# A change to a kernel

A Trainium2 kernel in raw Bass. Each change is traced through the code before it is run; then its result is given, and at the end why.

## The inputs

From the reference program:

~~~python
kernel_name = 'mk_adaln_ffn_d2_seqx_r4_2b4a86'
~~~

The reference program's inputs, by name, type and shape:

~~~text
x: float32 [2, 1024, 256]
fside_16xSxS_0: float32 [16, 1024, 1024]
cond_64: float32 [2, 64]
mask_BxS_bk0: bool [2, 1024]
L0_cond_g_in: float32 [256]
L0_cond_null_attn_bias: float32 [16]
L0_cond_Wq: float32 [256, 1024]
L0_cond_Wkv: float32 [256, 128]
L0_cond_Wo: float32 [1024, 256]
L0_cond_g_out: float32 [256]
L0_ffn_norm_weight: float32 [256]
L0_ffn_router_weight: float32 [16, 256]
L0_ffn_router_bias: float32 [16]
L0_ffn_fc1_weight: float32 [16, 1024, 256]
L0_ffn_fc1_bias: float32 [16, 1024]
L0_ffn_fc2_weight: float32 [16, 256, 1024]
L0_ffn_fc2_bias: float32 [16, 256]
L1_cond_wt: float32 [8, 256]
L1_cond_wg: float32 [8, 64]
L1_cond_w_gate: float32 [8, 256, 128]
L1_cond_w_up: float32 [8, 256, 128]
L1_cond_w_down: float32 [8, 128, 256]
L1_cond_sw_gate: float32 [256, 256]
L1_cond_sw_up: float32 [256, 256]
L1_cond_sw_down: float32 [256, 256]
L1_ffn_w_router: float32 [256, 8]
L1_ffn_w1: float32 [8, 256, 1024]
L1_ffn_b1: float32 [8, 1024]
L1_ffn_w2: float32 [8, 1024, 256]
L1_ffn_b2: float32 [8, 256]
~~~

## The kernel

This version passes the check below. Parts that the changes do not touch are left out, as marked.

~~~python
from contextlib import ExitStack
import concourse.bass as bass
from concourse import mybir
P = 128
F32 = mybir.dt.float32
I32 = mybir.dt.int32
U32 = mybir.dt.uint32
U8 = mybir.dt.uint8
F32R = mybir.dt.float32r
HIGH = -4096
ALU = mybir.AluOpType
ACT = mybir.ActivationFunctionType
AX = mybir.AxisListType.X
ds = bass.ds
B, N, D = 2, 1024, 256
KD = D // P
T = B * N // P
QT = N // P
H, DH = 16, 64
E0, F0 = 16, 1024
FC = F0 // P
# ... lines 22 to 31 left out
HT = T // HALVES
# ... lines 33 to 38 left out
EPS = 1e-5
# ... lines 40 to 44 left out
def bcast(ap, n):
    return ap.unsqueeze(2).to_broadcast([ap.shape[0], ap.shape[1], n])
def repeat(ap, n):
    return ap.unsqueeze(1).to_broadcast([ap.shape[0], n, ap.shape[1]])
def done(n):
    return n + 1
def moe_kernel(nc, x, bias, cond, condT, mask, g_in, null_bias, wq, wkv, wo, g_out, norm_w, rw, rb,
               w1, b1, w2, b2, wt, wg, wgate, wup, wdown, wdownT, wr, v1, c1, v2, c2, out, upto="end"):
    with ExitStack() as ctx:
        def sem(name):
            return ctx.enter_context(nc.semaphore(name))
        def sb(name, shape, dt=F32, into=ctx):
            return into.enter_context(nc.sbuf_tensor(name, shape, dt))
# ... lines 58 to 61 left out
        def ps(name, shape, into):
            return into.enter_context(nc.psum_tensor(name, shape, F32))
# ... lines 64 to 66 left out
        acc0 = dram("acc0", (B * N, D + 1))
# ... lines 68 to 72 left out
        ones = sb("ones", [P, P])
# ... lines 74 to 81 left out
        w_in = [sem(f"w_in{u}") for u in range(RING)]
        consts_done = sem("consts_done")
        x_in = sem("x_in")
# ... lines 85 to 87 left out
        def load_expert_at(eng, w1t, w2t, e, u):
            eng.dma_start(w1_sb[:, u], w1t[ds(e, 1)].rearrange("a (k p) f -> p (a k) f", p=P)).then_inc(w_in[u], 16)
            eng.dma_start(w2_sb[:, u], w2t[ds(e, 1)].rearrange("a (c p) d -> p (a c) d", p=P)).then_inc(w_in[u], 16)
# ... lines 91 to 104 left out
        lg_all = sb("lg", [P, T + 1, E0], into=mid)
        LT_all = sb("LT", [E0, B * N + P], into=mid)
        lg, LT = lg_all[:, 0:T], LT_all[:, 0:B * N]
        wq_in, wo_in = sem("wq_in"), sem("wo_in")
        att = ctx.enter_context(ExitStack())
        xnT = sb("xnT", [P, KD, B * N], into=att)
        kT = sb("kT", [P, B * N], into=att)
        v_sb = sb("v_sb", [P, T, DH], into=att)
        hide = sb("hide", [P, B * N], into=att)
        window = sb("window", [P, 2 * N - P], into=att)
        wq_sb = sb("wq_sb", [P, KD, H * DH], into=att)
        wo_sb = sb("wo_sb", [P, FC, D], into=att)
        wk2 = sb("wk2", [P, KD, 2, DH], into=att)
# ... lines 118 to 125 stand in the diff
        blockseq = sb("blockseq", [1, B, QT], into=att)
        anylive = sb("anylive", [1, B, QT], into=att)
        startf = sb("startf", [1, B], into=att)
        start = sb("start", [1, B], I32, into=att)
        zrow = sb("zrow", [P, D + 1], into=att)
        go_b = sb("go_b", [P, D], into=att)
        nw_b = sb("nw_b", [P, D], into=att)
        rw_sb = sb("rw_sb", [P, KD, E0], into=att)
# ... lines 134 to 140 stand in the diff
                sp.dma_start(mask8[:], mask.partition_broadcast(P)).then_inc(mask_in, 16)
                sp.dma_start(x_sb[:], x.rearrange("b (t p) d -> p (b t) d", p=P)).then_inc(x_in, 16)
# ... lines 143 to 149 stand in the diff
                sp.dma_start(rw_sb[:], rw).then_inc(att_in, 16)
                sp.dma_start(rb_b[:], rb.partition_broadcast(P)).then_inc(att_in, 16)
                sp.dma_start(go_b[:], g_out.partition_broadcast(P)).then_inc(att_in, 16)
# ... lines 153 to 165 stand in the diff
                pool.wait_ge(pool_step, 1)
                pool.affine_select(out=ident[:], in_=ident[:], compare_op=ALU.not_equal, fill=1.0, base=0,
                                   pattern=[[-1, P]], channel_multiplier=1).then_inc(consts_done, 1)
                pool.memset(ones[:], 1.0).then_inc(consts_done, 1)
                pool.memset(window[:], 0.0).then_inc(pool_step, 1)
                pool.wait_ge(pool_step, 2)
                pool.affine_select(out=window[:], in_=window[:], compare_op=ALU.is_ge, fill=HIDE, base=N - P,
                                   pattern=[[-1, 2 * N - P]], channel_multiplier=1).then_inc(pool_step, 1)
            @block.vector
            def _(dve):
                dve.wait_ge(mask_in, 16)
                dve.tensor_reduce(anylive[:], mask8[0:1, :].rearrange("p (b t k) -> p b t k", b=B, k=P),
                                  AX, ALU.max).then_inc(mask_step, 1)
# ... lines 179 to 182 left out
                dve.tensor_reduce(startf[:], anylive[:], AX, ALU.min).then_inc(mask_step, 1)
                dve.wait_ge(mask_step, 3)
                dve.tensor_scalar(start[:], startf[:], float(QT), None, ALU.add).then_inc(mask_step, 1)
                dve.tensor_scalar(hide[:], mask8[:], 1.0, -HIDE, ALU.subtract, ALU.mult).then_inc(mask_step, 1)
                dve.wait_ge(mask_step, 5)
        def live_tiles(eng, name, on_tile, on_keys=None, after=None):
            nq, nk = eng.alloc_register(name + "_nq"), eng.alloc_register(name + "_nk")
            eng.reg_mov(nq, 0)
            eng.reg_mov(nk, 0)
            with eng.Fori(0, B) as b:
                first = eng.value_load(start[0:1, ds(b, 1)], min_val=0, max_val=QT)
                with eng.If(first < QT):
                    with eng.Fori(first, QT) as qt:
                        if on_tile:
                            on_tile(b, qt, eng.snap(nq))
                        if on_keys:
                            with eng.Fori(first, qt + 1) as kt:
                                on_keys(b, qt, kt, eng.snap(nq), eng.snap(nk))
                                eng.reg_add(nk, nk, 1)
                        if after:
                            after(b, qt, eng.snap(nq), eng.snap(nk))
                        eng.reg_add(nq, nq, 1)
            return nq
        with ExitStack() as ph:
            xrow = sb("xrow", [P, D], into=ph)
# ... lines 208 to 215 stand in the diff
            sc = sb("sc", [P, H, P], into=ph)
            PT = sb("PT", [P, 2, 4, P], into=ph)
            O = sb("O", [P, H, DH], into=ph)
            OT = sb("OT", [P, FC, P], into=ph)
            qT = sb("qT", [P, FC, P], into=ph)
            kblk = sb("kblk", [P, P], into=ph)
            vblk = sb("vblk", [P, DH], into=ph)
            comb = sb("comb", [P, P], into=ph)
            st = sb("st", [P, 8, H], into=ph)
            MAX, LEN, TMAX, NEG, DIF, ALPHA, RS, RL = range(8)
            yr = sb("yr", [P, D], into=ph)
# ... lines 227 to 233 stand in the diff
            pO = ps("pO", [P, 2, 512], ph)
# ... lines 235 to 249 stand in the diff
                return tile.rearrange("p (a i r) k -> p a r i k", a=2, r=2)[:, g // 2, g % 2]
            def heads(g):
                return [8 * (g // 2) + g % 2 + 2 * i for i in range(4)]
            def keys_values_sp(sp):
# ... lines 254 to 259 stand in the diff
                    pool.tensor_copy(xnT[:, :, ds(b * N + qt * P, P)], xcol[:]).then_inc(xn_kept, 1)
                return live_tiles(pool, "pool_kv", tile)
            def keys_values_dve(dve):
                steps = [0]
                def link(ins):
                    steps[0] += 1
# ... lines 266 to 268 left out
                def tile_stats(b, qt, n):
                    t = b * QT + qt
                    dve.bn_stats(stats[:, ds(t, 1)].rearrange("p a s -> p (a s)"),
                                 x_sb[:, ds(t, 1)].rearrange("p a d -> p (a d)")).then_inc(stats_done, 1)
                tiles = live_tiles(dve, "dve_stats", tile_stats)
                dve.wait_ge(stats_done, done(dve.snap(tiles)))
                finish_moments(dve, link)
                link(dve.tensor_scalar(mom[:, TMP], mom[:, VAR], EPS, None, ALU.add))
                dve.wait_ge(rooted, 1)
                link(dve.reciprocal(mom[:, RSTD], mom[:, TMQ]))
                def tile(b, qt, n):
                    t = b * QT + qt
                    dve.wait_ge(xn_t, done(n))
                    dve.tensor_scalar(xrow[:], x_sb[:, ds(t, 1)].rearrange("p a d -> p (a d)"),
# ... lines 283 to 288 stand in the diff
                dve.wait_ge(unseen_kept, 1)
            def keys_values_act(act):
                act.wait_ge(att_in, 16 * ATT_LOADS)
                act.activation(nv2[:], repeat(nv[:], 2), ACT.Copy).then_inc(nv2_ready, 1)
                act.wait_ge(nv2_turned, 1)
# ... lines 294 to 302 stand in the diff
                    for k in range(KD):
                        act.activation(xcol[:, k], pt[:, k * P:(k + 1) * P], ACT.Copy, scale=gcol[:, k:k + 1]).then_inc(xn_col, 1)
                    act.wait_ge(kv_done, n + 1)
                    act.activation(kT[:, ds(b * N + qt * P, P)], pk[:, 0:P], ACT.Copy).then_inc(kv_kept, 1)
                    act.activation(v_sb[:, ds(b * QT + qt, 1)].rearrange("p a d -> p (a d)"), pv[:, 0:DH],
                                   ACT.Copy).then_inc(kv_kept, 1)
                live_tiles(act, "act_kv", tile)
            def keys_values_pe(pe):
                pe.wait_ge(consts_done, 3)
                pe.wait_ge(att_in, 16 * ATT_LOADS)
                pe.wait_ge(nv2_ready, 1)
                pe.transpose(pn[:, 0:P], nv2[:].rearrange("p a d -> p (a d)"), ident[:]).then_inc(nv2_turned, 1)
                pe.wait_ge(nv2_kept, 1)
# ... lines 316 to 318 left out
                ins.then_inc(unseen_done, 1)
                def tile(b, qt, n):
                    pe.wait_ge(xn_row, n + 1)
                    for k in range(KD):
                        ins = pe.transpose(pt[:, k * P:(k + 1) * P], xrow[:, k * P:(k + 1) * P], ident[:])
# ... lines 324 to 327 left out
                    pe.wait_ge(kv_kept, done(2 * n))
                    for k in range(KD):
                        pe.matmul(pk[:, 0:P], wk2[:, k].rearrange("p a d -> p (a d)"), xcol[:, k],
                                  start=(k == 0), stop=(k == KD - 1))
                    for k in range(KD):
                        ins = pe.matmul(pv[:, 0:DH], xcol[:, k], wv[:, k], start=(k == 0), stop=(k == KD - 1))
                    ins.then_inc(kv_done, 1)
                return live_tiles(pe, "pe_kv", tile)
# ... lines 336 to 346 stand in the diff
                        sp.wait_ge(bias_in, done(nk * 16))
                        sp.wait_ge(sc_ready, done(nk * 4))
                        sp.dma_start(bias_sb[:, ds(nk % 2, 1)].rearrange("p a h k -> p (a h) k"),
                                     bias[:, ds(qt * P, P), ds(kt * P, P)].rearrange("h q k -> q h k")).then_inc(bias_in, 16)
                    live_tiles(sp, "sp_att", None, keys)
                    sp.wait_ge(acc0_zero, 16)
                    for u in range(RING):
                        load_expert(sp, w1, w2, u, u)
                @block.gpsimd
# ... lines 356 to 362 stand in the diff
                        pool.tensor_tensor(comb[:], window[:, ds((kt - qt + QT - 1) * P, P)],
                                           hide[:, ds(b * N + kt * P, P)], ALU.add).then_inc(comb_ready, 1)
                        pool.tensor_copy(kblk[:], kT[:, ds(b * N + kt * P, P)]).then_inc(staged, 1)
                        pool.tensor_copy(vblk[:], v_sb[:, ds(b * QT + kt, 1)].rearrange("p a d -> p (a d)")).then_inc(staged, 1)
                        pool.wait_ge(comb_ready, nk + 1)
                        pool.wait_ge(bias_in, done(nk * 16 + 16))
# ... lines 369 to 375 stand in the diff
                        pe.wait_ge(f_step, n * FSTEP + FSTEP)
                        for k in range(KD):
                            ins = pe.transpose(pS[:, 0, k * P:(k + 1) * P], row[:, k * P:(k + 1) * P], ident[:])
                        ins.then_inc(row_turned, 1)
                    def route(n):
                        pe.wait_ge(col_ready, n + 1)
                        for k in range(KD):
                            ins = pe.matmul(pS[:, 1, 0:E0], col[:, k], rw_sb[:, k], start=(k == 0), stop=(k == KD - 1))
                        ins.then_inc(lg_done, 1)
                    def turn_logits(n):
# ... lines 386 to 393 stand in the diff
                                ins.then_inc(ot_done, 1)
                    def project(n):
                        pe.wait_ge(ot_ready, n + 1)
                        pe.wait_ge(ot_high, n + 1)
                        for c in range(FC):
                            ins = pe.matmul(pO[:, 0, 0:D], OT[:, c], wo_sb[:, c], start=(c == 0), stop=(c == FC - 1))
                        ins.then_inc(o_proj, 1)
                    def busy(bank, n):
                        for _ in range(n):
# ... lines 403 to 409 stand in the diff
                        for c in range(FC):
# ... lines 411 to 428 stand in the diff
                                ins.then_inc(s_done, 1)
                        busy(pT[:, 1, 0:P], 28)
                        def turn(g):
                            pe.wait_ge(p_ready, nk * 16 + 4 * g + 4)
                            if g >= 2:
                                pe.wait_ge(pt_ready, nk * 4 + g - 1)
                            for i, h in enumerate(heads(g)):
                                ins = pe.transpose(pT[:, g % 2, i * P:(i + 1) * P], sc[:, h], ident[:])
                            ins.then_inc(t_done, 1)
                        def weigh(g):
# ... lines 439 to 442 left out
                            ins.then_inc(pv_done, 1)
                        turn(0)
                        busy(pT[:, 1, 0:P], 6)
                        for g in range(1, 4):
                            turn(g)
                            weigh(g - 1)
                        weigh(3)
                    def after(b, qt, nq, nk):
                        pe.wait_ge(sc_ready, done(nk * 4 + 4))
                        turn_row(nq)
                        busy(pS[:, 3, 0:P], 14)
# ... lines 454 to 461 stand in the diff
                    turn_logits(tiles)
                @block.scalar
                def _(act):
# ... lines 465 to 473 stand in the diff
                    def rows_out(n, to, rows):
                        act.wait_ge(f_step, n * FSTEP + FSTEP)
                        act.dma_start(to, rows).then_inc(row_out, 16)
# ... lines 477 to 498 stand in the diff
                            act.wait_ge(k_step, done(nk * KSTEP + NEGATED[g]))
                            for h in heads(g):
                                act.activation(sc[:, h], sc[:, h], ACT.Exp, bias=st[:, NEG, h:h + 1],
                                               accum_out=st[:, RS, h:h + 1]).then_inc(p_ready, 1)
                        for g in range(3):
                            exps(g)
                        act.wait_ge(k_step, done(nk * KSTEP + NEGATED[3]))
                        act.activation(st[:, ALPHA], st[:, DIF], ACT.Exp).then_inc(alpha_ready, 1)
                        exps(3)
                    def after(b, qt, nq, nk):
                        columns(nq)
# ... lines 510 to 541 stand in the diff
                        dve.wait_ge(ot_done, 2 * n + 1)
# ... lines 543 to 568 stand in the diff
                        dve.wait_ge(lg_done, n + 1)
                        dve.tensor_tensor(lgr[:], pS[:, 1, 0:E0], rb_b[:], ALU.add).then_inc(lg_row, 1)
# ... lines 571 to 576 stand in the diff
                        dve.tensor_scalar(LT_all[:, ds(tile * P, P)], pS[0:E0, 2, 0:P], 1.0, None,
                                          ALU.mult).then_inc(q_done, 1)
                    dve.tensor_copy(pO[:, 0, 0:D], unseen[:]).then_inc(o_proj, 1)
                    def queries(b, qt, nq):
                        dve.wait_ge(ot_done, nq * 2 + 2)
# ... lines 582 to 589 stand in the diff
                        dve.wait_ge(k_done, done(nk * 2))
                        dve.wait_ge(k_step, done(at))
                        mine = [[by_bank(st[:, n], g) for n in range(8)] for g in range(4)]
                        def put(step, ins):
                            ins.then_inc(k_step, 1)
                        def add(g):
                            dve.wait_ge(bias_ready, done(nk * 4 + g + 1))
                            dve.wait_ge(s_done, nk * 4 + g + 1)
                            dve.tensor_tensor(by_bank(sc[:], g), pS[:, g].rearrange("p (i k) -> p i k", k=P),
                                              by_bank(bias_sb[:, ds(nk % 2, 1)].rearrange("p a h k -> p (a h) k"), g),
                                              ALU.add).then_inc(sc_ready, 1)
                        def largest(g, step):
                            dve.wait_ge(sc_ready, done(nk * 4 + g + 5))
                            put(step, dve.tensor_reduce(mine[g][TMAX], by_bank(sc[:], g), AX, ALU.max))
                        def joined(g, step, wait):
                            dve.wait_ge(k_step, done(at + wait))
                            put(step, dve.tensor_tensor(mine[g][TMAX], mine[g][TMAX], mine[g][MAX], ALU.max))
                        def shifts(g, step, wait):
                            dve.wait_ge(k_step, done(at + wait))
# ... lines 609 to 626 left out
                        dve.wait_ge(k_step, done(at + 16))
                        put(17, dve.tensor_copy(st[:, MAX], st[:, TMAX]))
                        def keep(g):
                            dve.wait_ge(t_done, nk * 4 + g + 1)
                            if g >= 2:
                                dve.wait_ge(pv_done, done(nk * 4 + g - 1))
# ... lines 633 to 636 left out
                        put(18, dve.tensor_tensor(O[:], O[:], bcast(st[:, ALPHA], DH), ALU.mult))
                        put(19, dve.tensor_tensor(st[:, LEN], st[:, LEN], st[:, ALPHA], ALU.mult))
                        keep(2)
                        keep(3)
                        dve.wait_ge(k_step, done(at + 19))
                        put(20, dve.tensor_tensor(st[:, LEN], st[:, LEN], st[:, RS], ALU.add))
                        for half in range(2):
                            dve.wait_ge(pv_done, done(nk * 4 + 2 * half + 2))
                            mine = O[:, 8 * half:8 * half + 8].rearrange("p h d -> p (h d)")
                            dve.tensor_tensor(mine, mine, pO[:, half], ALU.add).then_inc(k_done, 1)
                    def after(b, qt, nq, nk):
                        dve.wait_ge(k_done, done(nk * 2))
# ... lines 649 to 666 stand in the diff
        with ExitStack() as picked:
            b1_sb = sb("b1_sb", [P, E0, FC], into=picked)
            b2_sb = sb("b2_sb", [P, E0, D], into=picked)
            with ExitStack() as ph:
                top = sb("top", [P, 2, T], into=ph)
                chunk = sb("chunk", [P, CAP // 8, CW], into=ph)
# ... lines 673 to 694 left out
                soft, soft_exp, gates_out, step, e_in, chunk_in, lists_in, pe_step, c_step = [
                    sem(n) for n in ("soft", "soft_exp", "gates_out", "pick_step", "e_in", "chunk_in", "lists_in",
# ... lines 697 to 699 left out
                with nc.Block() as block:
                    @block.sync
                    def _(sp):
                        sp.dma_start(chunk[:, 0], LT[:].rearrange("e (c k) -> e c k", c=CPE)).then_inc(chunk_in, 16)
                        sp.dma_start(b1_sb[:], b1).then_inc(e_in, 16)
                        sp.dma_start(b2_sb[:].rearrange("p e d -> p (e d)"), b2.partition_broadcast(P)).then_inc(e_in, 16)
                        sp.wait_ge(soft, 5)
                        sp.dma_start(table[0:B * N, D:ROW].rearrange("(t p) e -> p t e", p=P), lg[:]).then_inc(gates_out, 16)
# ... lines 708 to 733 left out
                    def _(dve):
                        dve.tensor_reduce(top[:, 0], lg[:], AX, ALU.max).then_inc(soft, 1)
                        dve.wait_ge(soft, 1)
                        dve.tensor_tensor(lg[:], lg[:], bcast(top[:, 0], E0), ALU.subtract).then_inc(soft, 1)
                        dve.wait_ge(soft_exp, 1)
                        dve.tensor_reduce(top[:, 0], lg[:], AX, ALU.add).then_inc(soft, 1)
                        dve.wait_ge(soft, 3)
                        dve.reciprocal(top[:, 1], top[:, 0]).then_inc(soft, 1)
                        dve.wait_ge(soft, 4)
                        dve.tensor_tensor(lg[:], lg[:], bcast(top[:, 1], E0), ALU.mult).then_inc(soft, 1)
# ... lines 744 to 823 left out
                    def _(act):
                        act.wait_ge(soft, 2)
                        act.activation(lg[:], lg[:], ACT.Exp).then_inc(soft_exp, 1)
# ... lines 827 to 857 left out
            def expert_phase(tag, src, width, dst, out_width, gidx, sidx, gates, from_row, b1t, b2t, w1t, w2t,
                             experts, act_fn, counts):
                with ExitStack() as ph:
# ... lines 861 to 870 left out
                    (gathered, turned, xt_ready, fc1_done, gelu_done, fc2_done, y_read, yg_ready, scattered, gi_set,
                     si_set, spare_set) = [sem(f"{tag}_{n}") for n in names]
# ... lines 873 to 893 left out
                    with nc.Block() as block:
                        @block.sync
                        def _(sp):
                            for s in (fc2_done, y_read, yg_ready):
                                sp.sem_inc(s, 1)
                            with sp.Fori(0, experts // RING - 1) as r:
                                for u in range(RING):
                                    if counts is None:
                                        sp.wait_ge(fc2_done, done(RING * r + u + 1))
                                    else:
                                        end = sp.value_load(counts[1][0:1, ds(RING * r + u, 1)], min_val=0, max_val=BLK)
                                        sp.wait_ge(fc2_done, done(end))
                                    load_expert_at(sp, w1t, w2t, RING * r + u + RING, u)
                        @block.gpsimd
                        def _(pool):
                            def gather(j, n):
                                pool.tensor_copy(gi[:], gidx[:, ds(j, 1)] if not isinstance(j, int) else gidx[:, j:j + 1]).then_inc(gi_set, 1)
# ... lines 911 to 914 left out
                            pool.dma_start(held[:, 1:2], ones[:, 0:1]).then_inc(scattered, 16)
# ... lines 916 to 920 left out
                            def body(j, e, u):
# ... lines 922 to 928 left out
                                pool.tensor_copy(si[:], sidx[:, ds(j, 1)]).then_inc(si_set, 1)
                                pool.wait_ge(yg_ready, done(j + 1))
# ... lines 931 to 936 left out
                        def _(pe):
# ... lines 938 to 947 left out
                            def body(j, e, u):
# ... lines 949 to 956 left out
                                pe.wait_ge(y_read, done(j))
# ... lines 958 to 963 left out
                        def _(act):
                            def body(j, e, u):
                                act.wait_ge(fc2_done, done(j))
                                for c in range(FC):
                                    if c % 4 == 0:
                                        act.wait_ge(fc1_done, j * 2 + c // 4 + 1)
                                    act.activation(hT[:, c], pH[:, c // 4, (c % 4) * P:(c % 4 + 1) * P], act_fn,
                                                   bias=b1t[:, ds(e, 1), c]).then_inc(gelu_done, 1)
# ... lines 972 to 1010 left out
        before = sb("before", [P, P], into=late)
# ... lines 1012 to 1028 left out
        at = sb("at", [P, 2, HT], into=late)
# ... lines 1030 to 1056 left out
        M_SET, LESS, PROBS, BLOCKS, READ = range(1, 6)
# ... lines 1058 to 1064 left out
        class Slots:
# ... lines 1066 to 1073 left out
            def dve_first(self, dve, link):
                rows = router_rows(self.hf)
# ... lines 1076 to 1080 left out
            def dve_second(self, dve, link):
                rows = router_rows(self.hf)
# ... lines 1083 to 1105 left out
            def rows_out(self, eng):
                eng.wait_ge(r_dve, 5 * self.hf + PROBS)
                rows = slice(self.hf * HT * P, (self.hf + 1) * HT * P)
# ... lines 1109 to 1113 left out
            def dve_blocks(self, dve, link):
                mine = blocks[:, self.hf]
# ... lines 1116 to 1191 left out
        with ExitStack() as dense:
            NCH, CH = 4, 512
            TC = CH // P
# ... lines 1195 to 1208 left out
            lg = sb("lg2", [P, T, E1], into=dense)
# ... lines 1210 to 1221 left out
            half = TC * (D + 1)
# ... lines 1223 to 1257 left out
            with nc.Block() as block:
# ... lines 1259 to 1362 left out
                def _(pe):
# ... lines 1364 to 1412 left out
                    def busy(n):
                        for _ in range(n):
                            pe.transpose(pG[:, 0:P], ident[:], ident[:])
# ... lines 1416 to 1467 left out
                def _(act):
# ... lines 1469 to 1493 left out
                    for s in range(LAST + 1):
# ... lines 1495 to 1518 left out
                        if s == 1:
                            for c in range(NCH):
# ... lines 1521 to 1523 left out
                                act.activation(lT[:, c % 2], pl[0:2 * E1, c % 2], ACT.Identity,
                                               bias=cond_bias[:, c * CH // N:c * CH // N + 1]).then_inc(lt_ready, 1)
# ... lines 1526 to 1648 left out
        with ExitStack() as ph:
# ... lines 1650 to 1684 left out
            with nc.Block() as block:
# ... lines 1686 to 1786 left out
                def _(act):
# ... lines 1788 to 1800 left out
                    def body(j, q, first):
# ... lines 1802 to 1805 left out
                        for c in range(FC):
                            act.wait_ge(fc1_done, j * FC + c + 1)
                            act.activation(h[:, c], pH[:, c % HBANKS, 0:WIDE], ACT.Gelu_apprx_tanh,
                                           bias=c1_sb[:, e, c:c + 1]).then_inc(gelu_done, 1)
# ... lines 1810 to 1901 left out
~~~

## The check

Each version is built for the chip and then run in the instruction-level simulator with its race detector on. The run must end, and the outputs must be finite and agree with the reference within bounds. A version can fail by a data race, a semaphore race, a deadlock, NaN or inf, wrong values, a read of memory that it has not written, or a refusal by the build. The simulator fills memory that was never written with NaN and refuses most reads of bytes that still belong to an earlier tile.

## Change 1, to the kernel above

~~~diff
--- before.py
+++ after.py
@@ -118,8 +118,8 @@
         wv = sb("wv", [P, KD, DH], into=att)
         gcol = sb("gcol", [P, KD], into=att)
         mask8 = sb("mask8", [P, B * N], U8, into=att)
-        nkT = sb("nkT", [P, B], into=att)
-        nk2 = sb("nk2", [P, 2], into=att)
+        nkb = sb("nkb", [P, DH], into=att)
+        wn = sb("wn", [P, KD, H], into=att)
         nv = sb("nv", [P, DH], into=att)
         unseen = sb("unseen", [P, D], into=att)
         nullb = sb("nullb", [P, H], into=att)
@@ -134,7 +134,7 @@
         rb_b = sb("rb_b", [P, E0], into=att)
         att_in, mask_in, moments, rooted, zeroed, acc0_zero, mask_step, pool_step = [
             sem(n) for n in ("att_in", "mask_in", "moments", "rooted", "zeroed", "acc0_zero", "mask_step", "pool_step")]
-        ATT_LOADS = 12
+        ATT_LOADS = 11
         with nc.Block() as block:
             @block.sync
             def _(sp):
@@ -143,7 +143,7 @@
                 sp.dma_start(gcol[:], g_in).then_inc(att_in, 16)
                 for half in range(2):
                     sp.dma_start(wk2[:, :, half], wkv[:, 0:DH].rearrange("(k p) n -> p k n", p=P)).then_inc(att_in, 16)
-                    sp.dma_start(nkT[half * DH:(half + 1) * DH, :], condT).then_inc(att_in, 16)
+                sp.dma_start(nkb[:], cond[0:1, :].partition_broadcast(P)).then_inc(att_in, 16)
                 sp.dma_start(wv[:], wkv[:, DH:2 * DH].rearrange("(k p) n -> p k n", p=P)).then_inc(att_in, 16)
                 sp.dma_start(nv[:], cond[1:2, :].partition_broadcast(P)).then_inc(att_in, 16)
                 sp.dma_start(nullb[:], null_bias.partition_broadcast(P)).then_inc(att_in, 16)
@@ -153,13 +153,10 @@
                 sp.dma_start(nw_b[:], norm_w.partition_broadcast(P)).then_inc(att_in, 16)
                 sp.dma_start(wo_sb[:], wo.rearrange("(c p) d -> p c d", p=P)).then_inc(wo_in, 16)
                 sp.dma_start(wq_sb[:], wq.rearrange("(k p) n -> p k n", p=P)).then_inc(wq_in, 16)
-                sp.wait_ge(zeroed, 1)
-                sp.dma_start(acc0.rearrange("(t p) d -> p t d", p=P), repeat(zrow[:], T)).then_inc(acc0_zero, 16)
             @block.gpsimd
             def _(pool):
                 pool.iota(blockseq[:], pattern=[[0, B], [1, QT]], base=-QT, channel_multiplier=0,
                           allow_small_or_imprecise_dtypes=True).then_inc(consts_done, 1)
-                pool.memset(nk2[:], 0.0)
                 pool.memset(stats[:], 0.0)
                 pool.memset(zrow[:], 0.0).then_inc(zeroed, 1)
                 pool.memset(ident[:], 0.0).then_inc(pool_step, 1)
@@ -208,8 +205,8 @@
             xcol = sb("xcol", [P, KD, P], into=ph)
             nv2 = sb("nv2", [P, 2, DH], into=ph)
             nv2T = sb("nv2T", [P, P], into=ph)
-            nv2_ready, nv2_turned, nv2_kept, unseen_done, unseen_kept, nk2_done = [
-                sem(n) for n in ("nv2_ready", "nv2_turned", "nv2_kept", "unseen_done", "unseen_kept", "nk2_done")]
+            nv2_ready, nv2_turned, nv2_kept, unseen_done, unseen_kept, wn_parts, wn_done = [
+                sem(n) for n in ("nv2_ready", "nv2_turned", "nv2_kept", "unseen_done", "unseen_kept", "wn_parts", "wn_done")]
             stats_done, xn_row, xn_t, xn_col, xn_kept, kv_done, kv_kept = [
                 sem(n) for n in ("stats_done", "xn_row", "xn_t", "xn_col", "xn_kept", "kv_done", "kv_kept")]
             bias_sb = sb("bias_sb", [P, 2, H, P], into=ph)
@@ -227,7 +224,7 @@
             row = sb("row", [P, D], into=ph)
             col = sb("col", [P, KD, P], into=ph)
             st6 = sb("st6", [P, 6], into=ph)
-            mv = sb("mv", [P, 8], into=ph)
+            mv = sb("mv", [P, 10], into=ph)
             lgr = sb("lgr", [P, E0], into=ph)
             pS = ps("pS", [P, 4, 512], ph)
             pT = ps("pT", [P, 2, 512], ph)
@@ -235,15 +232,16 @@
             pt, pk, pv, pn = [pS[:, n] for n in range(4)]
             (q_proj, q_ready, null_done, q_step, bias_in, staged, comb_ready, bias_ready, s_done, sc_ready, k_step, p_ready,
              alpha_ready, t_done, pt_ready, pv_done, k_done, o_ready, ot_done, ot_ready, o_proj, q_done, f_step, f_root,
-             row_turned, col_ready, lg_done, lg_row, lt_done, lt_kept, row_out, ot_high, dead_kept, dead_rows) = [sem("t_" + n) for n in (
+             row_turned, col_ready, lg_done, lg_row, lt_done, lt_kept, row_out, ot_high, dead_kept, dead_rows, q_staged, dead_copy) = [sem("t_" + n) for n in (
                  "q_proj", "q_ready", "null_done", "q_step", "bias_in", "staged", "comb_ready", "bias_ready", "s_done",
                  "sc_ready", "k_step", "p_ready", "alpha_ready", "t_done", "pt_ready", "pv_done", "k_done", "o_ready",
                  "ot_done", "ot_ready", "o_proj", "q_done", "f_step", "f_root", "row_turned", "col_ready", "lg_done",
-                 "lg_row", "lt_done", "lt_kept", "row_out", "ot_high", "dead_kept", "dead_rows")]
+                 "lg_row", "lt_done", "lt_kept", "row_out", "ot_high", "dead_kept", "dead_rows", "q_staged", "dead_copy")]
             QSTEP = 4
             KSTEP = 20
             NEGATED = (5, 9, 13, 16)
-            FSTEP = 24
+            FSTEP = 9
+            ROOTED = 7
             def by_bank(tile, g):
                 if len(tile.shape) == 2:
                     return tile.rearrange("p (a i r) -> p a r i", a=2, r=2)[:, g // 2, g % 2]
@@ -254,6 +252,10 @@
                 for s in (stats_done, xn_t, xn_kept, kv_kept):
                     sp.sem_inc(s, 1)
             def keys_values_pool(pool):
+                pool.wait_ge(wq_in, 16)
+                pool.wait_ge(att_in, 16 * ATT_LOADS)
+                pool.tensor_tensor(sc[:].rearrange("p h (k d) -> p k h d", k=KD), wq_sb[:].rearrange("p k (h d) -> p k h d", d=DH),
+                                   nkb[:].unsqueeze(1).unsqueeze(1).to_broadcast([P, KD, H, DH]), ALU.mult).then_inc(wn_parts, 1)
                 def tile(b, qt, n):
                     pool.wait_ge(xn_col, 2 * n + 2)
                     pool.tensor_tensor(held[:, 0:1], ones[:, 0:1], ones[:, 0:1], ALU.mult)
@@ -283,6 +285,8 @@
                                       mom[:, MEAN, ds(t, 1)], mom[:, RSTD, ds(t, 1)],
                                       ALU.subtract, ALU.mult).then_inc(xn_row, 1)
                 live_tiles(dve, "dve_kv", tile)
+                dve.wait_ge(wn_parts, 1)
+                dve.tensor_reduce(wn[:], sc[:].rearrange("p h (k d) -> p k h d", k=KD), AX, ALU.add).then_inc(wn_done, 1)
                 dve.wait_ge(unseen_done, 1)
                 dve.wait_ge(att_in, 16 * ATT_LOADS)
                 dve.tensor_copy(unseen[:], pn[:, 0:D]).then_inc(unseen_kept, 1)
@@ -294,9 +298,6 @@
                 act.activation(nv2T[:], pn[:, 0:P], ACT.Copy).then_inc(nv2_kept, 1)
                 act.wait_ge(moments, 8)
                 act.activation(mom[:, TMQ], mom[:, TMP], ACT.Sqrt).then_inc(rooted, 1)
-                for half in range(2):
-                    rows = slice(half * DH, (half + 1) * DH)
-                    act.activation(nk2[rows, half:half + 1], nkT[rows, 0:1], ACT.Copy).then_inc(nk2_done, 1)
                 def tile(b, qt, n):
                     act.wait_ge(xn_t, done(n + 1))
                     act.wait_ge(xn_kept, done(n))
@@ -336,11 +337,12 @@
             with nc.Block() as block:
                 @block.sync
                 def _(sp):
-                    for s in (bias_in, pv_done, bias_ready, row_out, k_step, k_done, q_done):
+                    for s in (bias_in, pv_done, bias_ready, row_out, k_step, k_done, q_done, dead_kept, null_done):
                         sp.sem_inc(s, 1)
                     keys_values_sp(sp)
                     sp.sem_inc(ot_done, 2)
-                    for s in (o_ready, ot_ready, ot_high):
+                    sp.sem_inc(o_ready, 2)
+                    for s in (ot_ready, ot_high):
                         sp.sem_inc(s, 1)
                     sp.sem_inc(sc_ready, 5)
                     def keys(b, qt, kt, nq, nk):
@@ -356,7 +358,11 @@
                 def _(pool):
                     tiles = pool.snap(keys_values_pool(pool))
                     pool.wait_ge(kv_kept, done(tiles * 2))
+                    pool.wait_ge(xn_kept, done(tiles))
                     held_here(pool, 1)
+                    def queries(b, qt, nq):
+                        pool.wait_ge(null_done, done(nq))
+                        pool.tensor_copy(xcol[:], xnT[:, :, ds(b * N + qt * P, P)]).then_inc(q_staged, 1)
                     def keys(b, qt, kt, nq, nk):
                         pool.wait_ge(pv_done, done(nk * 4))
                         pool.wait_ge(bias_ready, done(nk * 4))
@@ -369,7 +375,7 @@
                         for g in range(4):
                             part = by_bank(bias_sb[:, ds(nk % 2, 1)].rearrange("p a h k -> p (a h) k"), g)
                             pool.tensor_tensor(part, part, repeat(comb[:], 4), ALU.add).then_inc(bias_ready, 1)
-                    live_tiles(pool, "pool_att", None, keys)
+                    live_tiles(pool, "pool_att", queries, keys)
                 @block.tensor
                 def _(pe):
                     def turn_row(n):
@@ -386,8 +392,9 @@
                         pe.wait_ge(lg_row, n + 1)
                         pe.transpose(pS[0:E0, 2, 0:P], lgr[:], ident[:]).then_inc(lt_done, 1)
                     def turn_heads(n):
-                        pe.wait_ge(o_ready, n + 1)
                         for c in range(FC):
+                            if c % 4 == 0:
+                                pe.wait_ge(o_ready, 2 * n + c // 4 + 1)
                             ins = pe.transpose(pT[:, c // 4, (c % 4) * P:(c % 4 + 1) * P],
                                                O[:, 2 * c:2 * c + 2].rearrange("p h d -> p (h d)"), ident[:])
                             if c % 4 == 3:
@@ -403,7 +410,7 @@
                             pe.transpose(bank, ident[:], ident[:])
                     projected = pe.snap(keys_values_pe(pe))
                     pe.wait_ge(unseen_kept, 1)
-                    pe.wait_ge(nk2_done, 2)
+                    pe.wait_ge(wn_done, 1)
                     pe.wait_ge(wq_in, 16)
                     def queries(b, qt, nq):
                         pe.wait_ge(xn_kept, done(projected))
@@ -411,18 +418,20 @@
                             for k in range(KD):
                                 ins = pe.matmul(pT[:, c // 4, (c % 4) * P:(c % 4 + 1) * P], wq_sb[:, k, c * P:(c + 1) * P],
                                                 xnT[:, k, ds(b * N + qt * P, P)], start=(k == 0), stop=(k == KD - 1))
-                        ins.then_inc(q_proj, 1)
-                        busy(pS[:, 3, 0:P], 28)
-                        pe.wait_ge(q_ready, nq * 2 + 2)
-                        pe.wait_ge(f_step, nq * FSTEP + 1)
-                        for c in range(FC):
-                            ins = pe.matmul(pO[:, 0, 2 * c:2 * c + 2], qT[:, c], nk2[:], start=True, stop=True)
+                            if c % 4 == 3:
+                                ins.then_inc(q_proj, 1)
+                        pe.wait_ge(q_staged, nq + 1)
+                        for k in range(KD):
+                            ins = pe.matmul(pO[:, 1, 0:H], xcol[:, k], wn[:, k], start=(k == 0), stop=(k == KD - 1))
                         ins.then_inc(null_done, 1)
+                        busy(pS[:, 3, 0:P], 4)
                     def keys(b, qt, kt, nq, nk):
                         pe.wait_ge(q_done, done(nq))
                         pe.wait_ge(staged, nk * 2 + 2)
                         for h in range(H):
                             at = (h % 2) * DH
+                            if h % 8 == 0:
+                                pe.wait_ge(q_ready, nq * 2 + h // 8 + 1)
                             ins = pe.matmul(pS[:, 2 * (h // 8) + h % 2, (h % 8 // 2) * P:(h % 8 // 2 + 1) * P],
                                             qT[at:at + DH, h // 2], kblk[at:at + DH, :], start=True, stop=True)
                             if h % 8 >= 6:
@@ -454,8 +463,8 @@
                         turn_heads(nq + 1)
                         route(nq)
                         busy(pS[:, 3, 0:P], 4)
+                        turn_logits(nq)
                         project(nq + 1)
-                        turn_logits(nq)
                     tiles = pe.snap(live_tiles(pe, "pe_att", queries, keys, after))
                     turn_row(tiles)
                     route(tiles)
@@ -465,9 +474,9 @@
                     keys_values_act(act)
                     last = act.alloc_register("act_last")
                     act.reg_mov(last, T)
-                    def root(n, at):
-                        act.wait_ge(f_step, n * FSTEP + at)
-                        act.activation(mv[:, 6:7], mv[:, 5:6], ACT.Sqrt).then_inc(f_root, 1)
+                    def root(n):
+                        act.wait_ge(f_step, n * FSTEP + ROOTED)
+                        act.activation(mv[:, 6:7], mv[:, 5:6], ACT.Sqrt, bias=mv[:, 2:3]).then_inc(f_root, 1)
                     def columns(n):
                         act.wait_ge(row_turned, n + 1)
                         act.activation(col[:].rearrange("p k t -> p (k t)"), pS[:, 0, 0:D], ACT.Copy).then_inc(col_ready, 1)
@@ -477,22 +486,26 @@
                     def dead_rows_out(n):
                         with act.If(n < 1):
                             act.wait_ge(f_step, FSTEP)
+                            act.activation(xrow[:], row[:], ACT.Copy).then_inc(dead_copy, 1)
+                            act.wait_ge(dead_copy, 1)
                             act.dma_start(table[0:B * N, 0:D].rearrange("(t p) d -> p t d", p=P),
-                                          repeat(row[:], T)).then_inc(dead_rows, 16)
+                                          repeat(xrow[:], T)).then_inc(dead_rows, 16)
+                            act.wait_ge(zeroed, 1)
+                            act.dma_start(acc0.rearrange("(t p) d -> p t d", p=P), repeat(zrow[:], T)).then_inc(acc0_zero, 16)
                     def dead_logits(n):
                         with act.If(n < 1):
                             act.wait_ge(lt_kept, 1)
-                            act.activation(lg[:], repeat(lg_all[:, T], T), ACT.Copy).then_inc(dead_kept, 1)
+                            act.activation(lg[:], repeat(lg_all[:, T], T), ACT.Copy)
                             act.wait_ge(q_done, done(1))
                             act.activation(LT[:].rearrange("e (t p) -> e t p", p=P), repeat(LT_all[:, B * N:], T),
-                                           ACT.Copy).then_inc(dead_kept, 1)
+                                           ACT.Copy).then_inc(dead_kept, T)
                     def queries(b, qt, nq):
-                        root(nq, 9)
-                        act.wait_ge(q_proj, nq + 1)
+                        act.activation(mv[:, 8:9], ones[:, 0:1], ACT.Sqrt)
                         for g in range(2):
+                            act.wait_ge(q_proj, nq * 2 + g + 1)
                             act.activation(qT[:, 4 * g:4 * g + 4].rearrange("p c q -> p (c q)"), pT[:, g], ACT.Copy,
                                            scale=DH ** -0.5).then_inc(q_ready, 1)
-                        root(nq, 22)
+                        root(nq)
                         dead_rows_out(nq)
                     def keys(b, qt, kt, nq, nk):
                         def exps(g):
@@ -510,32 +523,21 @@
                         act.wait_ge(ot_done, nq * 2 + 4)
                         act.activation(OT[:, FC // 2:FC].rearrange("p c q -> p (c q)"), pT[:, 1], ACT.Copy).then_inc(ot_high, 1)
                         dead_logits(nq)
+                        act.wait_ge(dead_rows, 16)
                         rows_out(nq, table[ds(act.snap(last) * P, P), 0:D], row[:])
                         act.reg_mov(last, b * QT + qt)
                     tiles = act.snap(live_tiles(act, "act_att", queries, keys, after))
-                    root(tiles, 9)
-                    root(tiles, 22)
+                    root(tiles)
                     columns(tiles)
                     dead_rows_out(tiles)
                     dead_logits(tiles)
+                    act.wait_ge(dead_rows, 16)
                     rows_out(tiles, table[ds(act.snap(last) * P, P), 0:D], row[:])
-                    act.wait_ge(dead_rows, 16)
                     act.wait_ge(row_out, done(16 * (tiles + 1)))
                     act.activation(held[:, 0:1], ones[:, 0:1], ACT.Copy)
                 @block.vector
                 def _(dve):
                     keys_values_dve(dve)
-                    def moments_of(at, rows):
-                        dve.bn_stats(st6[:], rows).then_inc(f_step, 1)
-                        dve.wait_ge(f_step, at + 1)
-                        dve.tensor_tensor(mv[:, 1:2], st6[:, 1:2], st6[:, 4:5], ALU.add).then_inc(f_step, 1)
-                        dve.tensor_tensor(mv[:, 2:3], st6[:, 1:2], st6[:, 4:5], ALU.subtract).then_inc(f_step, 1)
-                        dve.tensor_tensor(mv[:, 4:5], st6[:, 2:3], st6[:, 5:6], ALU.add).then_inc(f_step, 1)
-                        dve.wait_ge(f_step, at + 4)
-                        dve.tensor_scalar(mv[:, 0:1], mv[:, 1:2], 0.5, None, ALU.mult).then_inc(f_step, 1)
-                        dve.tensor_tensor(mv[:, 3:4], mv[:, 2:3], mv[:, 2:3], ALU.mult).then_inc(f_step, 1)
-                        dve.tensor_scalar(mv[:, 5:6], mv[:, 4:5], 1.0 / D, EPS, ALU.mult, ALU.add).then_inc(f_step, 1)
-                        dve.wait_ge(f_step, at + 7)
                     last = dve.alloc_register("dve_last")
                     dve.reg_mov(last, T)
                     def turned(n):
@@ -543,26 +545,25 @@
                         dve.tensor_copy(OT[:, 0:FC // 2].rearrange("p c q -> p (c q)"), pT[:, 0]).then_inc(ot_ready, 1)
                     def norms(n, heads_done):
                         at = n * FSTEP
+                        y = pO[:, 0, 0:D]
                         dve.wait_ge(o_proj, heads_done)
-                        dve.tensor_copy(yr[:], pO[:, 0, 0:D]).then_inc(f_step, 1)
+                        dve.bn_stats(st6[:], y).then_inc(f_step, 1)
                         dve.wait_ge(f_step, at + 1)
-                        moments_of(at + 1, yr[:])
-                        dve.scalar_tensor_tensor(mv[:, 5:6], mv[:, 3:4], 0.25, mv[:, 5:6], ALU.mult, ALU.add).then_inc(f_step, 1)
-                        dve.wait_ge(f_root, n * 2 + 1)
+                        dve.memset(mv[:, 9:10], 0.0)
+                        dve.bn_aggr(mv[:, 0:2], st6[:]).then_inc(f_step, 1)
+                        dve.wait_ge(f_step, at + 2)
+                        dve.scalar_tensor_tensor(yr[:], y, mv[:, 0:1], go_b[:], ALU.subtract, ALU.mult).then_inc(f_step, 1)
+                        dve.tensor_scalar(mv[:, 2:3], mv[:, 1:2], EPS, EPS * EPS, ALU.mult, ALU.add).then_inc(f_step, 1)
+                        dve.wait_ge(f_step, at + 3)
+                        dve.bn_stats(st6[:], yr[:]).then_inc(f_step, 1)
+                        dve.wait_ge(f_step, at + 5)
+                        dve.memset(mv[:, 9:10], 0.0)
+                        dve.bn_aggr(mv[:, 3:5], st6[:]).then_inc(f_step, 1)
+                        dve.wait_ge(f_step, at + 6)
+                        dve.scalar_tensor_tensor(mv[:, 5:6], mv[:, 3:4], mv[:, 3:4], mv[:, 4:5], ALU.mult, ALU.add).then_inc(f_step, 1)
+                        dve.wait_ge(f_root, n + 1)
                         dve.reciprocal(mv[:, 7:8], mv[:, 6:7]).then_inc(f_step, 1)
-                        dve.wait_ge(f_step, at + 10)
-                        dve.tensor_scalar(yr[:], yr[:], mv[:, 0:1], mv[:, 7:8], ALU.subtract, ALU.mult).then_inc(f_step, 1)
-                        dve.wait_ge(f_step, at + 11)
-                        dve.tensor_tensor(yr[:], yr[:], go_b[:], ALU.mult).then_inc(f_step, 1)
-                        dve.wait_ge(f_step, at + 12)
-                        moments_of(at + 12, yr[:])
-                        dve.tensor_tensor(mv[:, 4:5], mv[:, 0:1], mv[:, 0:1], ALU.mult).then_inc(f_step, 1)
-                        dve.scalar_tensor_tensor(mv[:, 5:6], mv[:, 3:4], 0.25, mv[:, 5:6], ALU.mult, ALU.add).then_inc(f_step, 1)
-                        dve.wait_ge(f_step, at + 21)
-                        dve.tensor_tensor(mv[:, 5:6], mv[:, 5:6], mv[:, 4:5], ALU.add).then_inc(f_step, 1)
-                        dve.wait_ge(f_root, n * 2 + 2)
-                        dve.reciprocal(mv[:, 7:8], mv[:, 6:7]).then_inc(f_step, 1)
-                        dve.wait_ge(f_step, at + 23)
+                        dve.wait_ge(f_step, at + 8)
                         dve.wait_ge(row_out, done(n * 16))
                         dve.scalar_tensor_tensor(row[:], yr[:], mv[:, 7:8], nw_b[:], ALU.mult, ALU.mult).then_inc(f_step, 1)
                     def router(n):
@@ -571,6 +572,7 @@
                     def keep(n):
                         tile = dve.snap(last)
                         dve.wait_ge(lg_row, n + 1)
+                        dve.wait_ge(dead_kept, done(n))
                         dve.tensor_scalar(lg_all[:, ds(tile, 1)].rearrange("p a e -> p (a e)"), lgr[:], 1.0, None,
                                           ALU.mult).then_inc(lt_kept, 1)
                         dve.wait_ge(lt_done, n + 1)
@@ -582,8 +584,8 @@
                         dve.memset(st[:, LEN], 1.0).then_inc(q_step, 1)
                         dve.tensor_copy(O[:], repeat(nv[:], H)).then_inc(q_step, 1)
                         norms(nq, nq + 1)
-                        dve.wait_ge(null_done, nq + 1)
-                        dve.tensor_tensor(st[:, MAX], pO[:, 0, 0:H], nullb[:], ALU.add).then_inc(q_step, 1)
+                        dve.wait_ge(null_done, done(nq + 1))
+                        dve.scalar_tensor_tensor(st[:, MAX], pO[:, 1, 0:H], DH ** -0.5, nullb[:], ALU.mult, ALU.add).then_inc(q_step, 1)
                     def keys(b, qt, kt, nq, nk):
                         at = nk * KSTEP
                         dve.wait_ge(q_step, nq * QSTEP + 3)
@@ -649,18 +651,18 @@
                         dve.wait_ge(k_step, done(nk * KSTEP))
                         dve.reciprocal(st[:, RL], st[:, LEN]).then_inc(q_step, 1)
                         dve.wait_ge(q_step, nq * QSTEP + 4)
-                        dve.tensor_tensor(O[:], O[:], bcast(st[:, RL], DH), ALU.mult).then_inc(o_ready, 1)
+                        for half in range(2):
+                            mine = O[:, 8 * half:8 * half + 8]
+                            dve.tensor_tensor(mine, mine, bcast(st[:, RL, 8 * half:8 * half + 8], DH), ALU.mult).then_inc(o_ready, 1)
                         turned(nq + 1)
                         router(nq)
                         keep(nq)
-                        dve.wait_ge(dead_kept, 2)
-                        dve.wait_ge(dead_rows, 16)
                         dve.reg_mov(last, b * QT + qt)
                     tiles = dve.snap(live_tiles(dve, "dve_att", queries, keys, after))
                     norms(tiles, tiles + 1)
                     router(tiles)
                     keep(tiles)
-                    dve.wait_ge(dead_kept, 2)
+                    dve.wait_ge(dead_kept, done(T))
         if upto == "att":
             return
         att.close()
~~~

### Trace

1. The hunks in order:
- Tiles `nkT`, `nk2` become `nkb` [P,64] and `wn` [P,2,16].
- `ATT_LOADS` goes from 12 to 11. The two `nkT` loads become one `nkb` load.
- The `acc0` zero DMA leaves SP, and the `nk2` memset goes.
- `nk2_done` becomes `wn_parts`, `wn_done`. `mv` grows to 10 columns. `q_staged` and `dead_copy` are new, and FSTEP goes from 24 to 9.
- Pool multiplies `wq_sb` by `nkb` into `sc`. DVE reduces that to `wn`. ACT loses the `nk2` copies.
- SP presets `dead_kept`, `null_done` by 1 and `o_ready` by 2.
- Pool stages `xnT` into `xcol`. PE waits per half on `o_ready` and `q_ready`, and the null product moves to `pO[:, 1]`.
- `turn_logits` precedes `project`.
- ACT has one root per tile, sends dead rows from `xrow`, zeroes `acc0`, and raises `dead_kept` by T.
- DVE `norms` is rewritten, and the `dead_kept` and `dead_rows` waits move.

2. Loads on `att_in`, before: gcol 1, wk2 2, nkT 2, wv, nv, nullb, rw, rb, go, nw = 12. After: 12 - 2 + 1 = 11. The constant agrees. `cond[0:1, :]` has the same form as the `nv` load and replaces column 0 of `condT`.

3. Is `wn` right and ordered? Pool waits `wq_in` 16 and `att_in` 176. Its three patterns are [P,2,16,64], three free dimensions each, all in SBUF, so GpSimd may run it. The `sc` view has steps 64, 128, 1, and the reduce over d gives [P,2,16], which is the shape of `wn`. DVE waits `wn_parts` 1 and PE waits `wn_done` 1. The next writer of `sc` is DVE's own `add`, later on the same queue and behind `dve.wait_ge(unseen_kept, 1)`, which waits for a DVE copy issued after the reduce. The contraction is sum over model rows of xn times (wq·nk). The factor `DH ** -0.5`, formerly inside `qT`, is now in the `scalar_tensor_tensor` for MAX. The algebra is equal.

4. Is `xcol` free when Pool stages into it? Pool first waits `kv_kept` done(2*tiles), which follows PE's `kv_done`, hence PE's last reads of `xcol`. `xn_kept` done(tiles) covers Pool's own `xnT` writes. For nq=0 Pool waits `null_done` 1, SP's preset; PE's first increment needs `q_staged` 1, so it cannot be the one that meets this wait. For nq=5 it waits 6 = 1 + 5 null products. DVE waits nq+2 = preset plus nq+1 products. Counts close.

5. Bank `pO[:, 1]`: could the null matmul overlap a DVE read? The last DVE reader is the half 1 add in `keys`. DVE then scales O and raises `o_ready`, and PE passes it in `turn_heads` before the next `queries`. Could `weigh` overwrite the null result or bank 0 before DVE reads them? `turn` waits `p_ready`, which follows the exponentials, which wait on `k_step` from DVE steps after the MAX instruction and after `norms`. Lines 439 to 442 are left out, but each `weigh` is issued behind such a `turn`. During `norms` DVE reads bank 0 while PE writes bank 1. The Trainium skill on PSUM makes collision a matter of bank and quadrant, so these do not collide.

6. `q_proj`: PE raises it at c=3 and c=7, and ACT waits 2nq+1 and 2nq+2. ACT may read `pT[:, 0]` while PE writes `pT[:, 1]`: different banks. `keys` waits `q_ready` 2nq+1 at h=0 (chunks 0 to 3 hold heads 0 to 7) and 2nq+2 at h=8. `busy(pT[:, 1, 0:P], 28)` comes after the head loop, so after ACT's read of bank 1. `busy` on `pS` bank 3 in `queries` follows `unseen_kept` the first time and `sc_ready` in `after` later.

7. `o_ready`: preset 2, two per tile. `turn_heads(nq+1)` waits 2nq+3, then 2nq+4. For nq=0, 3 needs the preset plus the first half; without the preset DVE reaches only 2. The halves of O are disjoint and match chunks 0 to 3 and 4 to 7.

8. `norms` increments: bn_stats 1, aggr 2, yr 3, mv2 4, bn_stats 5, aggr 6, mv5 7, reciprocal 8, row 9. FSTEP 9 and ROOTED 7 agree. Each consumer waits: aggr on 1, yr and mv2 on 2, second stats on 3, second aggr on 5, mv5 on 6, row on 8. The root's bias `mv[:, 2:3]` is step 4, under the wait for 7. Math: with z=(y-m)·g, z/sqrt(E[z²]+eps(v+eps)) equals the two norms chained; `mv2` is v·eps+eps², and `mv5` is mean²+var of z. The first `scalar_tensor_tensor` has one PSUM tensor input and one SBUF tensor, within the skill's limit of one PSUM tensor. The memsets touch column 9 only, and ACT's warm-up Sqrt touches column 8 only.

9. Does the root wait make a cycle? DVE `norms(n)` waits `f_root` n+1. ACT reaches the root after `q_proj`. PE's projection in `queries` waits only `xn_kept`. After the loop ACT calls `root(tiles)` first. No cycle.

10. Dead rows: DVE's `dead_rows` wait is gone, so is `row` overwritten under a DMA? The DMA now reads `xrow`, copied from `row` and fenced by `dead_copy`. DVE rewrites `row` after `row_out` 17, and ACT issues that DMA after the copy. PE's reads of `xrow` precede `q_proj`, and DVE's writes precede `f_step` 9. Table rows: ACT waits `dead_rows` 16 before any `rows_out`, so the full-table write cannot land over live rows. With zero live tiles the tail runs the same sequence once.

11. `acc0`: ACT waits `zeroed`, then issues, and SP waits `acc0_zero` 16 after its tile loop, so `zrow` stays alive and no engine ACT depends on stops there.

12. `dead_kept`: preset 1, then +16, final 17 = done(T). `keep(0)` waits 1. ACT's increment needs `lt_kept` 1 and `q_done` 2, both from `keep(0)`, so only the preset can meet it. `keep(1)` waits 2, so it needs ACT's increment, issued in `after(0)`; `keep(16)` waits 17, reached. The `lg` fill lost its increment; does its write finish before DVE writes `lg_all`? It precedes the signalling activation on ACT, whose queue the skill calls strict FIFO. An increment of 16 on a compute instruction is unusual beside the skill's "compute semaphores by 1"; whether the build objects is not shown, and that remains a residual risk.

13. PE order: `turn_logits(nq)` waits `lg_row`. DVE runs `turned`, `router`, `keep`, and none of them needs `project`. `turned` needs `ot_done`, raised earlier by PE. No cycle. `turn_logits` uses bank 2 while bank 1 may still be read by nobody after `lg_row`.

14. Weighing: no count, bank or operand breaks. The riskiest accesses are the `lg` fill without its own increment, closed by `then_inc(dead_kept, T)` behind it plus `dve.wait_ge(dead_kept, done(n))`, and the null product in `pO[:, 1]`, closed by `dve.wait_ge(null_done, done(nq + 1))`. The remaining doubt is the 16-step compute increment. The forecast is a pass.

Verdict before the run: it passes the check (chance of passing: 80 in 100).

### Result

The version passed the check. It also gave the right result on a Trainium2 chip.

## Why change 1 passed

A near version failed with a data race:

~~~text
RaceCondition: Single-core race (core 0)
WRITE(xcol) without proper synchronization with prior op READ(xcol) which is Pool instruction #20, but this WRITE is only synchronized with Pool instructions through #18.
Prior Instruction I-258 :  PL TensorCopy out=[dt.float32@xnT_set:R[Pool_tmp_267][[4096, 128], [2048, 2], [1, 128]]] in=[dt.float32@xcol_set:[[256, 128], [1, 256]]]  update:S[xn_kept]++1
Current Instruction I-316 :  PL TensorCopy out=[dt.float32@xcol_set:[[256, 128], [1, 256]]] in=[dt.float32@xnT_set:R[Pool_tmp_325][[4096, 128], [2048, 2], [1, 128]]]  update:S[t_q_staged]++1
~~~

From that version to this one (the hunks that bear on the fault; 9 others are left out):

~~~diff
--- before.py
+++ after.py
@@ -359,4 +359,5 @@
                     tiles = pool.snap(keys_values_pool(pool))
                     pool.wait_ge(kv_kept, done(tiles * 2))
+                    pool.wait_ge(xn_kept, done(tiles))
                     held_here(pool, 1)
                     def queries(b, qt, nq):
~~~

The riskiest new access is Pool's staging copy into `xcol` in `queries`. The last `pool.tensor_copy(xnT[:, :, ds(b * N + qt * P, P)], xcol[:])` of the key/value pass still reads `xcol`, and for nq=0 the wait on `null_done` is met by SP's preset of 1, so it orders nothing.

`kv_kept` does not help with that read. It follows PE's reads of `xcol`, and ACT's `act.wait_ge(xn_kept, done(n))` covers only copies before tile n, never the last one. `pool.wait_ge(xn_kept, done(tiles))` closes it, since done(tiles) = tiles + 1 is the preset plus every copy's completion.

The near version lacks this line; the 9 other hunks that differ are not printed. Its message names the pair: the READ(xcol) in I-258, which updates `xn_kept`, is Pool instruction #20, and the WRITE(xcol) in I-316, which updates `t_q_staged`, is synchronized only through #18.

The deciding rule comes from the message: a Pool write needs a wait or an explicit drain covering an earlier Pool read of the same bytes. The GPSIMD page says consecutive Pool instructions are no barrier between Q7 cores. Both copies start at the same partition, so each core would likely rewrite only what it had read itself; no chip run of the near version is shown.

The kernel before the change had no Pool write to `xcol` there.

The trace in hindsight. The forecast was right. Step 4 decided it only in part: it cites `xn_kept` done(tiles) but says it "covers Pool's own `xnT` writes", leaving out the same copies' reads of `xcol`, the pair in the message. Step 14 ranks other accesses as riskiest and omits this one. Recounted: `ATT_LOADS` 12 - 2 + 1 = 11; `f_step` 9 per tile; `dead_kept` 1 + 16 = 17. Step 12 closes the `lg` fill on strict FIFO, thin ground for completion order; the pass shows the checker accepts it. Its doubt about an increment of `T` is settled too: the build took it. Step 5 leans on left-out lines 439 to 442 for `weigh`.

To carry over. When a change makes Pool overwrite a buffer that an earlier Pool instruction reads, look for a Pool wait or an explicit drain that covers the last such read, as a wait on the semaphore it raises does; waits on other engines' readers cover it only if those engines had by then learned, by a wait of their own or through other engines, that the read was complete, and preset counts do not cover it.
